# A change to a kernel

A Trainium2 kernel in raw Bass. Each change is traced through the code before it is run; then its result is given, and at the end why.

## The inputs

From the reference program:

~~~python
kernel_name = 'mk_decoder_preln_d2_seqx_r8_a07fb5'
~~~

The reference program's inputs, by name, type and shape:

~~~text
x: float32 [1, 1024, 128]
ctx_768: float32 [1, 6404, 96]
L0_attn_w_q: float32 [128, 128]
L0_attn_w_k: float32 [128, 128]
L0_attn_w_v: float32 [128, 128]
L0_attn_w_o: float32 [128, 128]
L0_xattn_wq: float32 [128, 128]
L0_xattn_bq: float32 [128]
L0_xattn_wk: float32 [96, 128]
L0_xattn_bk: float32 [128]
L0_xattn_wv: float32 [96, 128]
L0_xattn_bv: float32 [128]
L0_xattn_wo: float32 [128, 128]
L0_xattn_bo: float32 [128]
L0_ffn_rw1: float32 [128, 512]
L0_ffn_rb1: float32 [512]
L0_ffn_rw2: float32 [512, 8]
L0_ffn_rb2: float32 [8]
L0_ffn_W1: float32 [8, 128, 512]
L0_ffn_b1: float32 [8, 512]
L0_ffn_W2: float32 [8, 512, 128]
L0_ffn_b2: float32 [8, 128]
L1_attn_Wq: float32 [128, 128]
L1_attn_bq: float32 [128]
L1_attn_Wdown: float32 [128, 32]
L1_attn_bdown: float32 [32]
L1_attn_Wup: float32 [32, 256]
L1_attn_bup: float32 [256]
L1_attn_Wout: float32 [128, 128]
L1_attn_bout: float32 [128]
L1_xattn_w_q: float32 [128, 1024]
L1_xattn_w_kv: float32 [96, 2048]
L1_xattn_w_out: float32 [1024, 128]
L1_xattn_b_out: float32 [128]
L1_ffn_Wg: float32 [128, 8]
L1_ffn_bg: float32 [8]
L1_ffn_W1: float32 [8, 128, 512]
L1_ffn_W2: float32 [8, 512, 128]
L1_ffn_W3: float32 [8, 128, 512]
~~~

## The kernel

This version passes the check below. Parts that the changes do not touch are left out, as marked.

~~~python
from contextlib import ExitStack
import numpy as np
import concourse.bass as bass
from concourse import mybir
from concourse.alu_op_type import AluOpType as ALU
F32, BF16, F32R = mybir.dt.float32, mybir.dt.bfloat16, mybir.dt.float32r
ACT = mybir.ActivationFunctionType
AX = mybir.AxisListType.X
P = 128
T, D = 1024, 128
TT = T // P
HALF = 512
HALVES = T // HALF
HEADS, DH = 16, D // 16
NCTX, DC = 6404, 96
KT = -(-NCTX // P)
NPAD = KT * P
LAST_ROWS = NCTX - (KT - 1) * P
EPS = 1e-5
MASKED = -1e30
GROUP = 4
GROUPS = HEADS // GROUP
PARTS = 3
ONE_ROW = PARTS * 32
DH2 = 64
FF, FC, EXPERTS = 512, 4, 8
LATENT = 32
class Mem:
    def __init__(self, nc, stack, prefix):
        self.nc, self.stack, self.prefix, self.sems = nc, stack, prefix, []
        stack.callback(self.zero_semaphores)
    def zero_semaphores(self):
        if self.sems:
            self.nc.clear_and_free_semaphores(self.sems)
            self.nc.all_engine_barrier()
    def sb(self, name, shape, dtype=F32):
        return self.stack.enter_context(self.nc.sbuf_tensor(f"{self.prefix}_{name}", shape, dtype))
    def sem(self, name):
        self.sems.append(self.nc.alloc_semaphore(name=f"{self.prefix}_{name}"))
        return self.sems[-1]
def chained(engine, sem):
    count = [0]
    def step(instruction):
        count[0] += 1
        instruction.then_inc(sem, 1)
        engine.wait_ge(sem, count[0])
    return step
def flat(t):
    return t.rearrange("p a b -> p (a b)")
# ... lines 50 to 77 left out
        def _(pool):
            pool.memset(power[:, :], -0.5).then_inc(power_set, 1)
            pool.wait_ge(power_set, 1)
            pool.wait_ge(var_ready, 1)
            pool.tensor_tensor(rstd[:, :], var[:, :], power[:, :], ALU.pow).then_inc(rstd_ready, 1)
        @block.tensor
        def _(pe):
            pe.wait_ge(xn_ready, 1)
            for t in range(TT):
                i = pe.transpose(PS[:, t // 4, (t % 4) * P:(t % 4 + 1) * P], xn[:, t, :], ident[:, :])
                if t % 4 == 3:
                    i.then_inc(turned, 1)
        @block.scalar
        def _(act):
            act.wait_ge(turned, 2)
            act.activation(xnT[:, HALF:T], PS[:, 1, :], ACT.Copy).then_inc(copied, 1)
def project_small_heads(nc, name, m, PS, keysT, krows, nkeys, wk, wv, qsrcT, wq, bq, kparts, qparts, Vall):
# ... lines 95 to 97 left out
    with ExitStack() as stack:
# ... lines 99 to 127 left out
        def _(act):
            for n, (kind, c, w) in enumerate(fills):
                act.wait_ge(filled, n + 1)
                if n >= 2:
                    act.wait_ge(part3, n - 1)
                    act.wait_ge(out[n % 2], 16 * PARTS * (n // 2))
                act.activation(biased[:, n % 2, 0:w], PS[:, n % 2, 0:w], ACT.Identity,
                               bias=bq if kind == "q" and bq is not None else 0.0).then_inc(biased_ok, 1)
                act.wait_ge(biased_ok, n + 1)
                act.activation(parts[:, n % 2, 0, 0:w], biased[:, n % 2, 0:w], ACT.Copy).then_inc(part1, 1)
                act.wait_ge(rest1, n + 1)
                act.activation(parts[:, n % 2, 1, 0:w], rest[:, n % 2, 0:w], ACT.Copy).then_inc(part2, 1)
# ... lines 140 to 155 left out
        def _(pool):
            pool.memset(Vall[:, 0:ntiles, :, DH:DH + 1], 1.0).then_inc(ones_set, 1)
            if nkeys % P:
                pool.wait_ge(ones_set, 1)
                pool.memset(Vall[:, ntiles - 1, :, DH:DH + 1], 0.0).then_inc(ones_set, 1)
                pool.wait_ge(ones_set, 2)
                pool.memset(Vall[0:nkeys % P, ntiles - 1, :, DH:DH + 1], 1.0).then_inc(ones_set, 1)
        @block.sync
        def _(sp):
            for n, (kind, c, w) in enumerate(fills):
                sp.wait_ge(part3, n + 1)
                dst = qparts if kind == "q" else kparts
                for j in range(PARTS):
                    sp.dma_start(dst[j, :, c:c + w], parts[:, n % 2, j, 0:w]).then_inc(out[n % 2], 16)
            for b in range(2):
                sp.wait_ge(out[b], 16 * PARTS * ((len(fills) - b + 1) // 2))
def attend_small_heads(nc, name, PS, ident, identb, ones_col, nkeys, kparts, qparts, Vall, O, causal=None):
# ... lines 173 to 175 left out
    WIDE = 4 * HALF
# ... lines 177 to 183 left out
    NMAX, NEXP = len(max_chunks), GROUP * ntiles
    def halves(kt):
        return [hf for hf in range(HALVES) if not causal or kt * P < (hf + 1) * HALF]
    last_tile = [max(kt for kt in range(ntiles) if hf in halves(kt)) for hf in range(HALVES)]
    LOADS = 2 * PARTS * PARTS
    PSf = PS[:, :, :].rearrange("p a b -> p (a b)")
    with ExitStack() as stack:
# ... lines 191 to 202 left out
        scored, exped, pv_done, out_copied, out_turned, inverted, normed = (
            m.sem("scored"), m.sem("exped"), m.sem("pv_done"), m.sem("out_copied"), m.sem("out_turned"),
            m.sem("inverted"), m.sem("normed"))
        block = stack.enter_context(nc.Block())
        ZEROS = 5
        @block.gpsimd
        def _(pool):
            pool.memset(Kst[:, :, :], 0.0).then_inc(zeroed, 1)
            pool.memset(Qst[:, :, :], 0.0).then_inc(zeroed, 1)
            pool.memset(Vst[:, :, :, :], 0.0).then_inc(zeroed, 1)
            pool.memset(prob[:, :, :], 0.0).then_inc(zeroed, 1)
            pool.wait_ge(zeroed, 4)
            pool.memset(Kst[ONE_ROW:ONE_ROW + 1, :, 0:nkeys], 1.0).then_inc(zeroed, 1)
            pool.wait_ge(zeroed, ZEROS)
            with pool.Fori(0, GROUPS) as g:
                pool.tensor_copy(Vst[:, :, :, 0:DH + 1],
                                 Vall[:, 0:ntiles, bass.ds(g * GROUP, GROUP), :]).then_inc(staged, 1)
                pool.wait_ge(pv_done, (g + 1) * ntiles)
        @block.sync
        def _(sp):
            sp.wait_ge(zeroed, ZEROS)
            def load(rows):
                for j in range(PARTS):
                    for i in range(PARTS):
                        r = 32 * j + 8 * i
                        for part, stack_, src in ((j, Kst, kparts), (i, Qst, qparts)):
                            w = npad if stack_ is Kst else T
                            sp.dma_start(stack_[r:r + DH, :, 0:w], src[part, rows, 0:w].rearrange(
                                "(h d) n -> d h n", d=DH)).then_inc(loaded, 16)
# ... lines 232 to 236 left out
        def _(pe):
            pe.wait_ge(zeroed, ZEROS)
            with pe.Fori(0, GROUPS) as g:
# ... lines 240 to 261 left out
                pe.wait_ge(staged, g + 1)
                def weigh(kt):
                    pe.wait_ge(exped, g * NEXP + GROUP * (kt + 1))
                    for hf in halves(kt):
                        for j in range(GROUP):
                            i = pe.matmul(PS[32 * j:32 * j + 32, 6 + hf, :], Vst[:, kt, j, :],
                                          prob[:, (kt % 2) * GROUP + j, hf * HALF:(hf + 1) * HALF],
                                          start=(kt == 0), stop=(kt == last_tile[hf]), tile_position=(0, 32 * j))
                    i.then_inc(pv_done, 1)
                for kt in range(ntiles):
                    for j in range(GROUP):
# ... lines 273 to 295 left out
        def _(act):
            act.wait_ge(zeroed, ZEROS)
            with act.Fori(0, GROUPS) as g:
# ... lines 299 to 302 left out
                for kt in range(ntiles):
                    for j in range(GROUP):
                        n = kt * GROUP + j
                        act.wait_ge(scored, g * NEXP + (n + 1))
                        if j == 0 and kt >= 2:
                            act.wait_ge(pv_done, g * ntiles + (kt - 1))
                        h0 = halves(kt)[0]
                        b = 2 * (n % 3)
                        act.activation(prob[:, (kt % 2) * GROUP + j, h0 * HALF:T],
                                       PSf[:, (b + h0) * HALF:(b + HALVES) * HALF], ACT.Exp,
                                       scale=scale).then_inc(exped, 1)
                act.wait_ge(pv_done, (g + 1) * ntiles)
                act.activation(heads_out[:, :], PSf[:, 6 * HALF:8 * HALF], ACT.Copy).then_inc(out_copied, 1)
        @block.vector
        def _(dve):
            with dve.Fori(0, GROUPS) as g:
                for c, (j, qt, k0, w, piece) in enumerate(max_chunks):
                    dve.wait_ge(max_scored, g * NMAX + (c + 1))
                    at = (c % 2) * WIDE
                    dve.tensor_reduce(top_piece[:, j * TT + qt, piece:piece + 1], PSf[:, at:at + w], AX,
                                      ALU.max).then_inc(max_reduced, 1)
                dve.wait_ge(max_reduced, (g + 1) * NMAX)
                dve.tensor_reduce(top[:, :], top_piece[:, :, :], AX, ALU.max).then_inc(top_ready, 1)
                for j in (2, 3):
                    dve.wait_ge(top_turned, g * GROUP + (j + 1))
# ... lines 328 to 337 left out
def attend_context_heads(nc, name, PS, ident, kparts, qparts, Vall, O):
    scale = 1.0 / float(np.sqrt(DH))
    WIDE = 4 * HALF
    CHUNK = 4
    NCH = -(-KT // CHUNK)
    NEXP = GROUP * KT
    first_items = [(j, qt, k0, min(WIDE, NCTX - k0), k0 // WIDE)
                   for j in range(GROUP) for qt in range(TT) for k0 in range(0, NCTX, WIDE)]
    FIRST_PIECES = -(-NCTX // WIDE)
    items = [(c, j, qt) for c in range(NCH) for j in range(GROUP) for qt in range(TT)]
    NMAX, NFIRST = len(items), len(first_items)
    BEHIND = 5
    PER_STEP = 8
    ORDER = ("max", 0, "max", "max", 1, "max", "half 0", "max", 2, "max", "half 1", "max", 3, "max")
    plan, taken = [], 0
    for kt in range(KT):
# ... lines 354 to 356 left out
        plan.append(items[taken - n:taken])
    left = items[taken:]
    def width(c):
        return min(CHUNK * P, NCTX - c * CHUNK * P)
    def loads_of(c, n):
        return n * ((NCH + 1 - c % 2) // 2) + (c // 2 + 1)
    PSf = PS[:, :, :].rearrange("p a b -> p (a b)")
    with ExitStack() as stack:
# ... lines 365 to 378 left out
        q_moved = m.sem("q_moved")
        scored, exped, pv_done, out_copied, out_turned, inverted, normed = (
            m.sem("scored"), m.sem("exped"), m.sem("pv_done"), m.sem("out_copied"), m.sem("out_turned"),
            m.sem("inverted"), m.sem("normed"))
        block = stack.enter_context(nc.Block())
        ZEROS = 5
        @block.gpsimd
        def _(pool):
            pool.memset(Kst[:, :, :], 0.0).then_inc(zeroed, 1)
            pool.memset(Qnext[:, :, :], 0.0).then_inc(zeroed, 1)
            pool.memset(Vst[:, :, :, :], 0.0).then_inc(zeroed, 1)
            pool.wait_ge(zeroed, 4)
            pool.memset(Kst[ONE_ROW:ONE_ROW + 1, :, 0:NCTX], 1.0).then_inc(zeroed, 1)
            pool.wait_ge(zeroed, ZEROS)
            with pool.Fori(0, GROUPS) as g:
                pool.tensor_copy(Vst[:, :, :, 0:DH + 1],
                                 Vall[:, 0:KT, bass.ds(g * GROUP, GROUP), :]).then_inc(staged, 1)
                pool.wait_ge(pv_done, (g + 1) * KT)
        @block.sync
        def _(sp):
            def load(stack_, src, rows, cols, done):
                for j in range(PARTS):
                    for i in range(PARTS):
                        r = 32 * j + 8 * i
                        part = j if stack_ is Kst else i
                        sp.dma_start(stack_[r:r + DH, :, cols], src[part, rows, cols].rearrange(
                            "(h d) n -> d h n", d=DH)).then_inc(done, 16)
# ... lines 406 to 408 left out
            with sp.Fori(0, GROUPS - 1) as g:
# ... lines 410 to 412 left out
                for c in range(NCH):
                    end = min(KT, (c + 1) * CHUNK)
                    sp.wait_ge(scored, g * NEXP + GROUP * end)
                    load(Kst, kparts, rows, slice(c * CHUNK * P, end * P), chunk_loaded[c % 2])
        @block.tensor
        def _(pe):
            LOADS = 16 * PARTS * PARTS
            def turn(n):
                pe.wait_ge(top_ready, n)
                for j in range(GROUP):
                    if j >= 2:
                        pe.wait_ge(top_negated, (n - 1) * GROUP + (j - 1))
                    for t in range(TT):
                        at = (j % 2) * T + t * P
                        i = pe.matmul(PSf[ONE_ROW:ONE_ROW + 1, at:at + P], top[:, j * TT + t:j * TT + t + 1],
                                      ident[:, :], start=True, stop=True, tile_position=(0, ONE_ROW))
                    i.then_inc(top_turned, 1)
            def group(g, last):
                done = [0]
                def take_max(item):
# ... lines 433 to 435 left out
                    if n == 0:
                        pe.wait_ge(q_loaded, (g + 2) * LOADS)
                        pe.wait_ge(normed, g + 1)
                    if j == 0 and qt == 0:
                        pe.wait_ge(chunk_loaded[c % 2], loads_of(c, g) * LOADS)
                    if n >= 2:
# ... lines 442 to 445 left out
                def score(kt, j):
                    n = kt * GROUP + j
                    if n >= 2:
                        pe.wait_ge(exped, g * NEXP + (n - 1))
                    for hf in range(HALVES):
                        i = pe.matmul(PS[:, 2 * (n % 2) + hf, :], Kst[:, j, kt * P:(kt + 1) * P],
                                      Qst[:, j, hf * HALF:(hf + 1) * HALF], start=True, stop=True)
                    i.then_inc(scored, 1)
                def weigh(kt, hf):
                    if hf == 0:
                        pe.wait_ge(exped, g * NEXP + GROUP * (kt + 1))
                    for j in range(GROUP):
                        i = pe.matmul(PS[32 * j:32 * j + 32, 4 + hf, :], Vst[:, kt, j, :],
                                      prob[:, (kt % 2) * GROUP + j, hf * HALF:(hf + 1) * HALF],
                                      start=(kt == 0), stop=(kt == KT - 1), tile_position=(0, 32 * j))
                    if hf == 1:
                        i.then_inc(pv_done, 1)
                pe.wait_ge(top_negated, (g + 1) * GROUP)
                pe.wait_ge(staged, g + 1)
                for kt in range(KT):
                    todo = [] if last else list(plan[kt])
                    for what in ORDER:
                        if what == "max":
                            if todo:
                                take_max(todo.pop(0))
                        elif isinstance(what, int):
                            score(kt, what)
                        elif kt >= 1:
                            weigh(kt - 1, int(what[-1]))
                todo = [] if last else list(left)
                for item in todo[:4]:
                    take_max(item)
                weigh(KT - 1, 0)
                weigh(KT - 1, 1)
                for item in todo[4:]:
                    take_max(item)
                if not last:
                    turn(g + 2)
                pe.wait_ge(out_copied, g + 1)
                if last:
                    pe.wait_ge(normed, g + 1)
                for t in range(TT):
# ... lines 488 to 507 left out
        def _(act):
            def move(n):
                act.wait_ge(q_loaded, n * (16 * PARTS * PARTS))
                for j in range(GROUP):
                    act.activation(Qst[:, j, :], Qnext[:, j, :], ACT.Copy).then_inc(q_moved, 1)
            def negate(n):
                act.wait_ge(q_moved, n * GROUP)
                for j in range(0, GROUP, 2):
                    act.wait_ge(top_turned, (n - 1) * GROUP + (j + 1))
                    if j >= 2:
                        act.wait_ge(top_negated, (n - 1) * GROUP + j)
                    act.activation(Qst[ONE_ROW:ONE_ROW + 1, j, :], PSf[ONE_ROW:ONE_ROW + 1, 0:T],
                                   ACT.Copy, scale=-1.0).then_inc(top_negated, 1)
            def group(g, last):
                for kt in range(KT):
                    for j in range(GROUP):
                        n = kt * GROUP + j
                        act.wait_ge(scored, g * NEXP + (n + 1))
                        if j == 0 and kt >= 2:
                            act.wait_ge(pv_done, g * KT + (kt - 1))
                        act.activation(prob[:, (kt % 2) * GROUP + j, :],
                                       PSf[:, (n % 2) * T:(n % 2 + 1) * T], ACT.Exp, scale=scale).then_inc(exped, 1)
                act.wait_ge(pv_done, (g + 1) * KT)
                act.activation(heads_out[:, :], PSf[:, 4 * HALF:6 * HALF], ACT.Copy).then_inc(out_copied, 1)
                if not last:
                    move(g + 2)
                    negate(g + 2)
# ... lines 535 to 541 left out
        def _(dve):
            def negate(n):
                dve.wait_ge(q_moved, n * GROUP)
                for j in range(1, GROUP, 2):
                    dve.wait_ge(top_turned, (n - 1) * GROUP + (j + 1))
                    dve.wait_ge(top_negated, (n - 1) * GROUP + j)
                    dve.tensor_scalar(Qst[ONE_ROW:ONE_ROW + 1, j, :], PSf[ONE_ROW:ONE_ROW + 1, T:2 * T],
                                      -1.0, None, ALU.mult).then_inc(top_negated, 1)
            def finish(g):
                dve.wait_ge(out_turned, g + 1)
                turned = PSf[:, 6 * HALF:8 * HALF].rearrange("p (t j c) -> p t j c", t=TT, j=GROUP)
                dve.reciprocal(inv[:, :, :], turned[:, :, :, DH:DH + 1].rearrange("p t j c -> p t (j c)")
                               ).then_inc(inverted, 1)
                dve.wait_ge(inverted, g + 1)
                rows = slice(g * 32, g * 32 + 32) if isinstance(g, int) else bass.ds(g * 32, 32)
                dve.tensor_tensor(O[:, :, rows].rearrange("p t (j d) -> p t j d", d=DH),
                                  turned[:, :, :, 0:DH], inv[:, :, :].unsqueeze(3).to_broadcast([P, TT, GROUP, DH]),
                                  ALU.mult).then_inc(normed, 1)
            dve.memset(Qst[:, :, :], 0.0).then_inc(zeroed, 1)
            for n, (j, qt, k0, w, piece) in enumerate(first_items):
                dve.wait_ge(first_scored, n + 1)
                at = (n % 2) * WIDE
                dve.tensor_reduce(top_piece[:, j * TT + qt, piece:piece + 1], PSf[:, at:at + w], AX,
                                  ALU.max).then_inc(first_reduced, 1)
            dve.wait_ge(first_reduced, NFIRST)
            dve.tensor_reduce(top[:, :], top_piece[:, :, 0:FIRST_PIECES], AX, ALU.max).then_inc(top_ready, 1)
            negate(1)
            dve.memset(inv[:, :, :], 1.0).then_inc(normed, 1)
            with dve.Fori(0, GROUPS - 1) as g:
                for n, (c, j, qt) in enumerate(items):
                    dve.wait_ge(max_scored, g * NMAX + (n + 1))
                    dve.tensor_reduce(top_piece[:, j * TT + qt, c:c + 1], PS[:, 6 + n % 2, 0:width(c)], AX,
                                      ALU.max).then_inc(max_reduced, 1)
                dve.wait_ge(max_reduced, (g + 1) * NMAX)
                dve.tensor_reduce(top[:, :], top_piece[:, :, :], AX, ALU.max).then_inc(top_ready, 1)
                negate(g + 2)
                finish(g)
            finish(GROUPS - 1)
def project_out(nc, name, PS, O, x, w, bias_row, ones_row, ident):
    with ExitStack() as stack:
        m = Mem(nc, stack, name)
        OT = m.sb("OT", [P, T])
# ... lines 584 to 586 left out
        def _(pe):
            for t in range(TT):
                i = pe.transpose(PS[:, t // 4, (t % 4) * P:(t % 4 + 1) * P], O[:, t, :], ident[:, :])
                if t % 4 == 3:
                    i.then_inc(turned, 1)
            pe.wait_ge(copied, 2)
            for t in range(TT):
                at = PS[:, 2 + t // 4, (t % 4) * P:(t % 4 + 1) * P]
                i = pe.matmul(at, OT[:, t * P:(t + 1) * P], w, start=True, stop=bias_row is None)
                if bias_row is not None:
                    i = pe.matmul(at, ones_row, bias_row, start=False, stop=True)
            i.then_inc(summed, 1)
        @block.scalar
        def _(act):
            for b in range(2):
                act.wait_ge(turned, b + 1)
                act.activation(OT[:, b * HALF:(b + 1) * HALF], PS[:, b, :], ACT.Copy).then_inc(copied, 1)
        @block.vector
        def _(dve):
            dve.wait_ge(summed, 1)
            dve.tensor_tensor(flat(x[:, :, :]), flat(x[:, :, :]), flat(PS[:, 2:4, :]), ALU.add).then_inc(added, 1)
def attend_over_heads(nc, name, PS, xnT, O, A, ones_row):
    HQ = DH // 2
    with ExitStack() as stack:
# ... lines 611 to 630 left out
        def _(sp):
            for dst, src in ((wq[:, :], A["mla_wq"]), (wdown[:, :], A["mla_wdown"]), (wup[:, :], A["mla_wup"]),
                             (bq[:, :], A["mla_bq"]), (bdown[:, :], A["mla_bdown"]), (trig[:, :, :, :], A["trig"])):
                sp.dma_start(dst, src).then_inc(loaded, 16)
# ... lines 635 to 666 left out
        def rope(engine, step, dst, src, a, b, done):
            cos = trig[:, 0, :, :].unsqueeze(2).to_broadcast([P, TT, HEADS, HQ])
            sin = trig[:, 1, :, :].unsqueeze(2).to_broadcast([P, TT, HEADS, HQ])
            x1, x2 = src[:, :, :, 0:HQ], src[:, :, :, HQ:DH]
            step(engine.tensor_tensor(a, x1, cos, ALU.mult))
            step(engine.tensor_tensor(b, x2, sin, ALU.mult))
            step(engine.tensor_tensor(dst[:, :, :, 0:HQ], a, b, ALU.subtract))
            step(engine.tensor_tensor(a, x1, sin, ALU.mult))
            step(engine.tensor_tensor(b, x2, cos, ALU.mult))
            engine.tensor_tensor(dst[:, :, :, HQ:DH], a, b, ALU.add).then_inc(done, 1)
# ... lines 677 to 701 left out
        def _(dve):
# ... lines 703 to 715 left out
            totr = total[:, :, :].rearrange("p t h -> p (t h)")
            step(dve.tensor_reduce(topr, rows, AX, ALU.max))
            dve.tensor_tensor(rows, rows, topr.unsqueeze(2).to_broadcast([P, TT * HEADS, HEADS]),
                              ALU.subtract).then_inc(shifted, 1)
# ... lines 720 to 723 left out
                              ALU.mult).then_inc(divided, 1)
            for n in range(TT, 2 * TT):
                dve.wait_ge(multiplied, n + 1)
                dve.tensor_reduce(O[:, n - TT, :], prod[:, n % 2, :].rearrange("p (a g) -> p a g", g=HEADS), AX,
                                  ALU.add).then_inc(reduced, 1)
def attend_wide_heads(nc, name, PS, ident, ctxT, xnT, x, O, A, ones_row):
    scale = DH2 ** -0.5
    KF = -(-NPAD // HALF)
    VF = -(-KT // 4)
    MF = -(-NCTX // HALF)
    PAIRS = HEADS // 2
    finish = [("y", k) for k in range(TT // 2)]
    prepare = [("q", hf) for hf in range(HALVES)] + [("k", 0)]
    for f in range(KF):
        prepare += [("k", f + 1)] if f + 1 < KF else []
        prepare += [("m", qt, f) for qt in range(TT)]
    first = prepare + [("next v", 0)]
    def plan_of(last):
        spread = finish + ([] if last else prepare)
        plan = []
        for kt in range(KT):
            items = [("v", f) for f in range(1, VF) if kt == max(1, 4 * f - 3)]
            if kt == 4 * VF - 3 and not last:
                items.append(("next v", 0))
            end = -(-len(spread) * (kt + 1) // STEPS)
            plan.append(items + spread[min(len(spread), -(-len(spread) * kt // STEPS)):min(len(spread), end)])
        return plan
    STEPS = KT - 1
    plans = {last: plan_of(last) for last in (False, True)}
    orders = {last: [item for items in plans[last] for item in items] for last in (False, True)}
    copies_of = {"q": 2, "k": 1, "v": 1, "next v": 1, "m": 0, "y": 0}
    def copies_to(order, i):
        return sum(copies_of[item[0]] for item in order[:i])
    NFIRST, NSIDE = len(first), len(orders[False])
    CFIRST, COPIES = copies_to(first, NFIRST), copies_to(orders[False], NSIDE)
    PSf = PS[:, :, :].rearrange("p a b -> p (a b)")
    SIDE = 6
    with ExitStack() as stack:
        m = Mem(nc, stack, name)
        kA, kB = m.sb("kA", [P, 2, NPAD], F32R), m.sb("kB", [P, 2, NPAD], F32R)
        qA, qB = m.sb("qA", [P, 2, T], F32R), m.sb("qB", [P, 2, T], F32R)
        vals = m.sb("vals", [P, 2, 4, 2 * DH2], F32R)
        wk, wq, wv = m.sb("wk", [DC, 2, P]), m.sb("wq", [P, 2, P]), m.sb("wv", [DC, 2, P])
        wo, bo, ones_col = m.sb("wo", [P, 2, D]), m.sb("bo", [1, D]), m.sb("ones_col", [P, 1])
        prob, prob_sum = m.sb("prob", [P, 2, T]), m.sb("prob_sum", [P, 2, T])
        prob_hi, prob_lo = m.sb("prob_hi", [P, 2, T], F32R), m.sb("prob_lo", [P, 2, T], F32R)
        top_piece, top = m.sb("top_piece", [P, TT, MF]), m.sb("top", [P, TT])
        head_out = flat(O[:, :, :])
        inv, scaled = m.sb("inv", [P, 2, 1]), m.sb("scaled", [P, 2, D])
        zeroed, bo_loaded = m.sem("zeroed"), m.sem("bo_loaded")
        wv_loaded = [m.sem("wv_loaded0"), m.sem("wv_loaded1")]
        w_loaded, wo_loaded = [m.sem("w_loaded0"), m.sem("w_loaded1")], [m.sem("wo_loaded0"), m.sem("wo_loaded1")]
        high_ready, low_ready, summed = m.sem("high_ready"), m.sem("low_ready"), m.sem("summed")
        side_filled, side_copied, side_freed = m.sem("side_filled"), m.sem("side_copied"), m.sem("side_freed")
        top_ready, top_turned, top_negated = m.sem("top_ready"), m.sem("top_turned"), m.sem("top_negated")
        scored, exped, pv_done, out_copied = m.sem("scored"), m.sem("exped"), m.sem("pv_done"), m.sem("out_copied")
        inverted, multiplied, added = m.sem("inverted"), m.sem("multiplied"), m.sem("added")
        bias_summed, bias_added = m.sem("bias_summed"), m.sem("bias_added")
        block = stack.enter_context(nc.Block())
        def side_base(h):
            return h * NSIDE + NFIRST
        def copies_base(h):
            return h * COPIES + CFIRST
        def buffer(u, kt):
            return (u * KT + kt) % 2
        def value_slot(item, u):
            return ((u + (item[0] == "next v")) * VF + item[1]) % 2
        @block.gpsimd
        def _(pool):
            for n, (at, value) in enumerate((
                    (kB[DH2:P, :, :].bitcast(F32), 0.0), (qB[DH2:P, :, :].bitcast(F32), 0.0),
                    (kB[DH2:DH2 + 1, :, 0:NCTX].bitcast(F32), 1.0), (ones_col[:, :], 1.0),
                    (head_out, 0.0))):
                pool.memset(at, value).then_inc(zeroed, 1)
                pool.wait_ge(zeroed, n + 1)
# ... lines 799 to 814 left out
        def _(sp):
            def load_head(head, u):
                sp.dma_start(wk[:, u, :].unsqueeze(1), A["x1_wk"][:, head, :]).then_inc(w_loaded[u], 16)
                sp.dma_start(wq[:, u, :].unsqueeze(1), A["x1_wq"][:, head, :]).then_inc(w_loaded[u], 16)
            def load_out(head, u):
                sp.dma_start(wo[:, u, :].unsqueeze(1), A["x1_wo"][:, head, :]).then_inc(wo_loaded[u], 16)
            def load_values(cols, u):
                sp.dma_start(wv[:, u, :], A["x1_wv"][:, cols]).then_inc(wv_loaded[u], 16)
# ... lines 823 to 829 left out
            used = orders[False].index(("k", KF - 1)) + 1
            values_used = orders[False].index(("v", VF - 1)) + 1
            with sp.Fori(0, PAIRS - 1) as p:
                for u in range(2):
# ... lines 834 to 842 left out
        def _(pe):
# ... lines 844 to 873 left out
            def turn(n):
                pe.wait_ge(top_ready, n)
                for t in range(TT):
                    i = pe.matmul(PSf[DH2:DH2 + 1, SIDE * HALF + t * P:SIDE * HALF + (t + 1) * P], top[:, t:t + 1],
                                  ident[:, :], start=True, stop=True, tile_position=(0, DH2))
                i.then_inc(top_turned, 1)
            def head(p, u, h, last):
                v = 1 - u
                plan, order = plans[last], orders[last]
                done = [0]
                pe.wait_ge(top_negated, h + 1)
                pe.wait_ge(wo_loaded[u], (p + 1) * 16)
                pe.wait_ge(wv_loaded[u], (p + 1) * 16)
                if not last:
                    pe.wait_ge(w_loaded[v], (p + 1 + u) * 32)
                    pe.wait_ge(wv_loaded[v], (p + 1 + u) * 16)
                def take(item):
                    if item == ("y", 0):
                        pe.wait_ge(out_copied, h + 1)
                        pe.wait_ge(summed, h * KT + 2)
                    side(item, done[0], side_base(h), v)
                    done[0] += 1
                def score(kt, hf):
                    at = PS[:, 2 * (kt % 2) + hf, :]
                    pe.matmul(at, kA[:, u, kt * P:(kt + 1) * P], qA[:, u, hf * HALF:(hf + 1) * HALF],
                              start=True, stop=False)
                    return pe.matmul(at, kB[:, u, kt * P:(kt + 1) * P], qB[:, u, hf * HALF:(hf + 1) * HALF],
                                     start=False, stop=True)
                def weigh(kt, part):
                    f, b = kt // 4, buffer(u, kt)
                    for hf in range(HALVES):
                        i = pe.matmul(PS[:, 4 + hf, :], vals[:, value_slot(("v", f), u), kt % 4, :],
                                      part[:, b, hf * HALF:(hf + 1) * HALF],
                                      start=(kt == 0 and part is prob_hi), stop=(kt == KT - 1 and part is prob_lo))
                    return i
                def weigh_high(kt):
                    pe.wait_ge(high_ready, h * KT + (kt + 1))
                    if kt == 0:
                        pe.wait_ge(out_copied, h + 1)
                        pe.wait_ge(side_freed, side_base(h))
                    elif kt % 4 == 0:
                        pe.wait_ge(side_freed, side_base(h) + (order.index(("v", kt // 4)) + 1))
                    weigh(kt, prob_hi)
                def weigh_low(kt):
                    pe.wait_ge(low_ready, h * KT + (kt + 1))
                    weigh(kt, prob_lo).then_inc(pv_done, 1)
                for kt in range(KT):
                    items = list(plan[kt])
                    if kt >= 2:
                        pe.wait_ge(exped, h * KT + (kt - 1))
                    for hf in range(HALVES):
                        i = score(kt, hf)
                        if hf == 1:
                            i.then_inc(scored, 1)
                        if items:
                            take(items.pop(0))
                    if kt >= 1:
                        weigh_high(kt - 1)
                        weigh_low(kt - 1)
                    for item in items:
                        take(item)
                weigh_high(KT - 1)
                if not last:
                    turn(h + 2)
                weigh_low(KT - 1)
            pe.wait_ge(zeroed, 5)
            pe.wait_ge(bo_loaded, 16)
            pe.wait_ge(w_loaded[0], 32)
            pe.wait_ge(wv_loaded[0], 16)
            for i, item in enumerate(first):
                side(item, i, 0, 0)
            turn(1)
            def pair(p, last):
                for u in range(2):
                    head(p, u, p * 2 + u, last and u == 1)
            with pe.Fori(0, PAIRS - 1) as p:
                pair(p, False)
            pair(PAIRS - 1, True)
            pe.wait_ge(out_copied, HEADS + 1)
            pe.wait_ge(summed, HEADS * KT + 2)
            pe.wait_ge(wo_loaded[0], (PAIRS + 1) * 16)
            for i, item in enumerate(finish):
                if i < 2:
                    pe.wait_ge(side_freed, side_base(HEADS - 1) + len(orders[True]))
# ... lines 958 to 962 left out
        def _(act):
            def side(item, i, h, v):
                if not copies_of[item[0]]:
                    return
                bank = SIDE + i % 2
# ... lines 968 to 976 left out
                else:
                    f = item[1]
                    k = min(4, KT - 4 * f)
                    if h is not None and f != 1:
                        act.wait_ge(pv_done, h * KT + (4 * f - 4 if f else 4 * VF - 4))
                    act.activation(vals[:, value_slot(item, 1 - v), 0:k, 0:DH2],
                                   PS[:, bank, 0:k * P].rearrange("p (t c) -> p t c", t=k)[:, :, 0:DH2],
                                   ACT.Copy).then_inc(side_copied, 1)
            def negate(n, v):
                act.wait_ge(top_turned, n)
                act.activation(qB[DH2:DH2 + 1, v, :], PSf[DH2:DH2 + 1, SIDE * HALF:(SIDE + 2) * HALF], ACT.Copy,
                               scale=-1.0).then_inc(top_negated, 1)
            def head(p, u, h, last):
                plan = plans[last]
                done = 0
                for kt in range(KT):
                    for item in plan[kt][:2]:
                        side(item, done, h, 1 - u)
                        done += 1
                    act.wait_ge(scored, h * KT + (kt + 1))
                    if kt >= 2:
                        act.wait_ge(pv_done, h * KT + (kt - 1))
                    at, b = PSf[:, 2 * (kt % 2) * HALF:(2 * (kt % 2) + 2) * HALF], buffer(u, kt)
                    act.activation(prob_hi[:, b, :], at, ACT.Exp, scale=scale).then_inc(high_ready, 1)
                    act.wait_ge(summed, h * KT + (kt + 1))
                    act.activation(prob[:, b, :], at, ACT.Exp, scale=scale).then_inc(exped, 1)
                    for item in plan[kt][2:]:
                        side(item, done, h, 1 - u)
                        done += 1
                if not last:
                    negate(h + 2, 1 - u)
                act.wait_ge(pv_done, (h + 1) * KT)
                act.activation(head_out, PSf[:, 4 * HALF:6 * HALF], ACT.Copy).then_inc(out_copied, 1)
            act.wait_ge(zeroed, 5)
            act.wait_ge(out_copied, 1)
            for i, item in enumerate(first):
                side(item, i, None, 0)
            negate(1, 0)
            def pair(p, last):
                for u in range(2):
                    head(p, u, p * 2 + u, last and u == 1)
            with act.Fori(0, PAIRS - 1) as p:
                pair(p, False)
            pair(PAIRS - 1, True)
        @block.vector
        def _(dve):
            def side(item, i, base, copied, outputs, v):
# ... lines 1024 to 1041 left out
                elif item[0] == "m":
                    qt, f = item[1], item[2]
                    w = min(HALF, NCTX - f * HALF)
                    dve.wait_ge(side_filled, base + (i + 1))
                    dve.tensor_reduce(top_piece[:, qt, f:f + 1], PS[:, bank, 0:w], AX, ALU.max).then_inc(side_freed, 1)
                else:
                    k = item[1]
                    y = PS[:, bank, 0:2 * (D + 1)].rearrange("p (u c) -> p u c", u=2)
                    dve.wait_ge(side_filled, base + (i + 1))
                    dve.reciprocal(inv[:, :, :], y[:, :, D:D + 1]).then_inc(inverted, 1)
                    dve.wait_ge(inverted, outputs + (k + 1))
                    dve.tensor_tensor(scaled[:, :, :], y[:, :, 0:D], inv[:, :, :].to_broadcast([P, 2, D]),
                                      ALU.mult).then_inc(side_freed, 1)
                    dve.wait_ge(side_freed, base + (i + 1))
                    dve.tensor_tensor(x[:, 2 * k:2 * k + 2, :], x[:, 2 * k:2 * k + 2, :], scaled[:, :, :],
                                      ALU.add).then_inc(added, 1)
                    dve.wait_ge(added, outputs + (k + 1))
            def maximum(freed):
                dve.wait_ge(side_freed, freed)
                dve.tensor_reduce(top[:, :], top_piece[:, :, :], AX, ALU.max).then_inc(top_ready, 1)
            dve.wait_ge(out_copied, 1)
            for i, item in enumerate(first):
                side(item, i, 0, copies_to(first, i + 1), None, 0)
            maximum(NFIRST)
            def low(h, u, kt):
                b = buffer(u, kt)
                dve.wait_ge(exped, h * KT + (kt + 1))
                dve.tensor_tensor(prob_lo[:, b, :], prob[:, b, :], prob_hi[:, b, :].bitcast(F32),
                                  ALU.subtract).then_inc(low_ready, 1)
            def pair(p, last):
                for u in range(2):
                    h = p * 2 + u
                    end = last and u == 1
                    done = 0
                    for kt in range(KT):
                        for item in plans[end][kt][:2] + [None] + plans[end][kt][2:]:
                            if item is None:
                                if kt >= 1:
                                    low(h, u, kt - 1)
                                continue
                            side(item, done, side_base(h), copies_base(h) + copies_to(orders[end], done + 1),
                                 h * len(finish), 1 - u)
                            done += 1
                    if not end:
                        maximum(side_base(h) + NSIDE)
                    low(h, u, KT - 1)
            with dve.Fori(0, PAIRS - 1) as p:
                pair(p, False)
            pair(PAIRS - 1, True)
            for i, item in enumerate(finish):
                side(item, i, side_base(HEADS - 1) + len(orders[True]), None, HEADS * len(finish), 1)
            dve.wait_ge(bias_summed, 1)
            dve.tensor_tensor(flat(x[:, :, :]), flat(x[:, :, :]), flat(PS[:, 0:2, :]), ALU.add).then_inc(bias_added, 1)
def experts(nc, name, PS, ident, xn, xnT, x, A, ones_row, second):
    W = 3
    with ExitStack() as stack:
        m = Mem(nc, stack, name)
        bias_g = m.sb("bias_g", [1, EXPERTS])
        wg = m.sb("wg", [P, FC, EXPERTS])
        if not second:
            rw1, rb1 = m.sb("rw1", [P, FF]), m.sb("rb1", [P, FC])
            b1, b2 = m.sb("b1", [P, 2, FC]), m.sb("b2", [1, EXPERTS, D])
# ... lines 1104 to 1122 left out
        FILLS = FC * HALVES
# ... lines 1124 to 1133 left out
            def load(e, u):
                sp.dma_start(w1[:, u, :].unsqueeze(1), A[name + "_w1"][:, e, :]).then_inc(w_loaded[u], 16)
                sp.dma_start(w2[:, u, :, :].unsqueeze(1), A[name + "_w2"][:, e, :, :]).then_inc(w_loaded[u], 16)
                if second:
                    sp.dma_start(w3[:, u, :].unsqueeze(1), A[name + "_w3"][:, e, :]).then_inc(w_loaded[u], 16)
                else:
                    sp.dma_start(b1[:, u, :].unsqueeze(1), A[name + "_b1"][:, e, :]).then_inc(w_loaded[u], 16)
# ... lines 1141 to 1147 left out
        def _(pool):
            for e in range(EXPERTS):
                pool.memset(order[:, :, e:e + 1], float(EXPERTS - e)).then_inc(order_set, 1)
        @block.tensor
        def _(pe):
            pe.wait_ge(small, 16 * n_small)
            if not second:
                for n in range(FILLS):
                    c, hf = n // HALVES, n % HALVES
# ... lines 1157 to 1169 left out
            with pe.Fori(0, EXPERTS // 2) as i2:
                for u in range(2):
# ... lines 1172 to 1192 left out
                    for t in range(TT):
                        at = PS[:, 4 + t // 4, (t % 4) * P:(t % 4 + 1) * P]
                        for c in range(FC):
                            i = pe.matmul(at, hid[:, c, t * P:(t + 1) * P], w2[:, u, c, :], start=(c == 0),
                                          stop=second and c == FC - 1)
                        if not second:
                            i = pe.matmul(at, ones_row, b2[:, bass.ds(e, 1), :].rearrange("k a n -> k (a n)"),
                                          start=False, stop=True)
# ... lines 1201 to 1203 left out
        def _(act):
            if not second:
                act.wait_ge(small, 16 * n_small)
                for n in range(FILLS):
# ... lines 1208 to 1213 left out
            with act.Fori(0, EXPERTS // 2) as i2:
                for u in range(2):
                    e = i2 * 2 + u
                    if not second:
                        act.wait_ge(w_loaded[u], (i2 + 1) * (16 * W))
                    if second:
# ... lines 1220 to 1232 left out
        def _(dve):
            step = chained(dve, chain)
            full = [P, TT, EXPERTS]
            def wide(a):
                return a[:, :].unsqueeze(2).to_broadcast(full)
# ... lines 1238 to 1240 left out
            for top, hot in ((m1, hot1), (m2, hot2)):
                step(dve.tensor_reduce(top[:, :], sc[:, :, :], AX, ALU.max))
                step(dve.tensor_tensor(key[:, :, :], sc[:, :, :], wide(top), ALU.is_equal))
                step(dve.tensor_tensor(key[:, :, :], key[:, :, :], order[:, :, :], ALU.mult))
                step(dve.tensor_reduce(kmax[:, :], key[:, :, :], AX, ALU.max))
                step(dve.tensor_tensor(hot[:, :, :], order[:, :, :], wide(kmax), ALU.is_equal))
                if hot is hot1:
# ... lines 1248 to 1282 left out
def decoder(nc, A, out):
    with ExitStack() as stack:
        m = Mem(nc, stack, "k")
        PS = stack.enter_context(nc.psum_tensor("PS", [P, 8, HALF], F32))
        x, xn, xnT = m.sb("x", [P, TT, D]), m.sb("xn", [P, TT, D]), m.sb("xnT", [P, T])
        O = m.sb("O", [P, TT, D])
# ... lines 1289 to 1292 left out
        kparts = nc.dram_tensor("kparts", (PARTS, P, NPAD), BF16, kind="Internal").ap()
        qparts = nc.dram_tensor("qparts", (PARTS, P, T), BF16, kind="Internal").ap()
        kparts0 = nc.dram_tensor("kparts0", (PARTS, P, T), BF16, kind="Internal").ap()
        qparts0 = nc.dram_tensor("qparts0", (PARTS, P, T), BF16, kind="Internal").ap()
# ... lines 1297 to 1306 left out
                def _(sp):
                    sp.dma_start(x[:, :, :], A["x"].rearrange("(t p) d -> p t d", p=P)).then_inc(loaded, 16)
                    sp.dma_start(w[:, :, :], A["self_w"]).then_inc(loaded, 16)
                    sp.dma_start(ctxT[:, :], A["ctxT"]).then_inc(loaded, 16)
                    sp.wait_ge(loaded, 48)
# ... lines 1312 to 1343 left out
                def _(sp):
                    for dst, src in ((w[:, :, :], "x0_w"), (wkv[:, :, :], "x0_wkv"), (bq[:, :], "x0_bq"),
                                     (bo[:, :], "x0_bo")):
                        sp.dma_start(dst, A[src]).then_inc(loaded, 16)
                    sp.wait_ge(loaded, 64)
# ... lines 1349 to 1364 left out
                def _(sp):
                    sp.dma_start(wout[:, :], A["mla_wout"]).then_inc(loaded, 16)
                    sp.dma_start(bout[:, :], A["mla_bout"]).then_inc(loaded, 16)
                    sp.wait_ge(loaded, 32)
# ... lines 1369 to 1374 left out
        with ExitStack() as s1:
            b = Mem(nc, s1, "end")
            stored = b.sem("stored")
            block = s1.enter_context(nc.Block())
            @block.sync
            def _(sp):
                sp.dma_start(out.rearrange("o (t p) d -> p (o t) d", p=P), x[:, :, :]).then_inc(stored, 16)
                sp.wait_ge(stored, 16)
def layouts(i):
    def arr(n):
        return np.asarray(i[n])
    def rows(a, c):
        return a.reshape(c, P, -1).transpose(1, 0, 2)
# ... lines 1388 to 1393 left out
    def twice(w):
        w = w.reshape(w.shape[0], HEADS, DH2)
        return np.concatenate([np.concatenate([w, w], axis=2), z((w.shape[0], 1, 2 * DH2), np.float32)], axis=1)
# ... lines 1397 to 1421 left out
def kernel(**inputs):
# ... lines 1423 to 1426 left out
    for name, a in layouts(inputs).items():
        a = np.ascontiguousarray(a)
        arrays[f"in_{name}"] = a
        A[name] = nc.dram_tensor(f"in_{name}", a.shape, mybir.dt.from_np(a.dtype), kind="ExternalInput").ap()
    out = nc.dram_tensor("out_x", (1, T, D), F32, kind="ExternalOutput").ap()
# ... lines 1432 to 1435 left out
~~~

## The check

Each version is built for the chip and then run in the instruction-level simulator with its race detector on. The run must end, and the outputs must be finite and agree with the reference within bounds. A version can fail by a data race, a semaphore race, a deadlock, NaN or inf, wrong values, a read of memory that it has not written, or a refusal by the build. The simulator fills memory that was never written with NaN and refuses most reads of bytes that still belong to an earlier tile. The race detector takes semaphore waits and drains, with what follows from them, as order. Queue order serves between TensorE's matmuls and transposes, except in the row-tile case below; on another engine it does not order a compute instruction's write after an earlier compute instruction's read, whatever the distance. It also counts as data races, when nothing orders them, two engines on one PSUM bank and 32-partition quadrant, reads included; two matmuls from different row tiles of one tiling mode into one bank and quadrant; and two Pool instructions in which different Q7 cores both read or both write the same 16 partitions, the cores being counted from each operand's start partition. A wait on an engine's compute instruction covers its earlier compute instructions. Most reads of SBUF or PSUM bytes last written under another tensor's name are refused, padding included.

## Change 1, to the kernel above

~~~diff
--- before.py
+++ after.py
@@ -742,8 +742,8 @@
         spread = finish + ([] if last else prepare)
         plan = []
         for kt in range(KT):
-            items = [("v", f) for f in range(1, VF) if kt == max(1, 4 * f - 3)]
-            if kt == 4 * VF - 3 and not last:
+            items = [("v", f) for f in range(1, VF) if kt == 4 * f - 2]
+            if kt == 4 * VF - 2 and not last:
                 items.append(("next v", 0))
             end = -(-len(spread) * (kt + 1) // STEPS)
             plan.append(items + spread[min(len(spread), -(-len(spread) * kt // STEPS)):min(len(spread), end)])
@@ -774,6 +774,7 @@
         wv_loaded = [m.sem("wv_loaded0"), m.sem("wv_loaded1")]
         w_loaded, wo_loaded = [m.sem("w_loaded0"), m.sem("w_loaded1")], [m.sem("wo_loaded0"), m.sem("wo_loaded1")]
         high_ready, low_ready, summed = m.sem("high_ready"), m.sem("low_ready"), m.sem("summed")
+        high_used = m.sem("high_used")
         side_filled, side_copied, side_freed = m.sem("side_filled"), m.sem("side_copied"), m.sem("side_freed")
         top_ready, top_turned, top_negated = m.sem("top_ready"), m.sem("top_turned"), m.sem("top_negated")
         scored, exped, pv_done, out_copied = m.sem("scored"), m.sem("exped"), m.sem("pv_done"), m.sem("out_copied")
@@ -913,7 +914,7 @@
                         pe.wait_ge(side_freed, side_base(h))
                     elif kt % 4 == 0:
                         pe.wait_ge(side_freed, side_base(h) + (order.index(("v", kt // 4)) + 1))
-                    weigh(kt, prob_hi)
+                    weigh(kt, prob_hi).then_inc(high_used, 1)
                 def weigh_low(kt):
                     pe.wait_ge(low_ready, h * KT + (kt + 1))
                     weigh(kt, prob_lo).then_inc(pv_done, 1)
@@ -929,10 +930,12 @@
                             take(items.pop(0))
                     if kt >= 1:
                         weigh_high(kt - 1)
-                        weigh_low(kt - 1)
                     for item in items:
                         take(item)
+                    if kt >= 2:
+                        weigh_low(kt - 2)
                 weigh_high(KT - 1)
+                weigh_low(KT - 2)
                 if not last:
                     turn(h + 2)
                 weigh_low(KT - 1)
@@ -995,7 +998,8 @@
                         done += 1
                     act.wait_ge(scored, h * KT + (kt + 1))
                     if kt >= 2:
-                        act.wait_ge(pv_done, h * KT + (kt - 1))
+                        act.wait_ge(high_used, h * KT + (kt - 1))
+                        act.wait_ge(low_ready, h * KT + (kt - 1))
                     at, b = PSf[:, 2 * (kt % 2) * HALF:(2 * (kt % 2) + 2) * HALF], buffer(u, kt)
                     act.activation(prob_hi[:, b, :], at, ACT.Exp, scale=scale).then_inc(high_ready, 1)
                     act.wait_ge(summed, h * KT + (kt + 1))
@@ -1066,6 +1070,8 @@
             def low(h, u, kt):
                 b = buffer(u, kt)
                 dve.wait_ge(exped, h * KT + (kt + 1))
+                if kt >= 2:
+                    dve.wait_ge(pv_done, h * KT + (kt - 1))
                 dve.tensor_tensor(prob_lo[:, b, :], prob[:, b, :], prob_hi[:, b, :].bitcast(F32),
                                   ALU.subtract).then_inc(low_ready, 1)
             def pair(p, last):
@@ -1074,7 +1080,8 @@
                     end = last and u == 1
                     done = 0
                     for kt in range(KT):
-                        for item in plans[end][kt][:2] + [None] + plans[end][kt][2:]:
+                        items = plans[end][kt]
+                        for item in items[:2] + [None] + items[2:]:
                             if item is None:
                                 if kt >= 1:
                                     low(h, u, kt - 1)
~~~

### Trace

1. Diff in order.
- `plan_of`: `("v", f)` moves from kt = max(1, 4f-3) to 4f-2, and `("next v", 0)` from 4·VF-3 to 4·VF-2. This touches `vals` slots, side banks 6 and 7, and the indices in `orders`.
- One new semaphore, `high_used`.
- PE: `weigh_high` increments `high_used`; `weigh_low(kt-2)` now runs at the end of iteration kt, with `weigh_low(KT - 2)` added after the loop. Banks 4 and 5.
- ACT: the wait on `pv_done` becomes waits on `high_used` and `low_ready`, before `prob_hi` and `prob` are written.
- DVE: `low` gains a `pv_done` wait for `prob_lo`; `items` is only a local name.

2. Constants: KT = ceil(6404/128) = 51, VF = KF = MF = 13, STEPS = 50. `prepare` holds 2+1+12+104 = 119 items, and with 4 "y" items `spread` has 123. New v positions: f=1 at 2, f=2 at 6, f=12 at 46; "next v" at 50, inside `range(51)`. Is any item lost? The spread slice at kt=49 ends at 123 and at kt=50 it is empty, so plan[50] is just `("next v", 0)`. Each f falls once. NSIDE and COPIES keep their values, and `used`, `values_used` and `order.index` are recomputed from the same list, so all engines agree.

3. Counts on PE. In-loop highs are 0..49 (iterations 1..50), then 50: 51 `high_used` increments per head. In-loop lows are 0..48 (iterations 2..50), then 49 and 50: 51 `pv_done` increments. The base h·51 therefore holds for both. The start flag is on high(0), the first matmul of the group in iteration 1; the stop is on low(50), still the last issued. Highs and lows interleave differently but add into the same banks 4 and 5, each with one open group. The Trainium skill says MATMULs complete in program order, so the accumulation is complete at the final `pv_done`.

4. `prob_hi` overwrite. `buffer` is (u·51+kt)%2: it alternates through head changes too (u=0, kt=50 gives 0; u=1, kt=0 gives 1). At kt the old data is tile kt-2. Its readers are `weigh_high(kt-2)` and DVE `low(kt-2)`. `act.wait_ge(high_used, h * KT + (kt - 1))` counts highs 0..kt-2, and `low_ready` at the same value counts lows 0..kt-2 from DVE. At kt=2 both waits want h·51+1; at kt=50, h·51+49. For kt 0 and 1 the previous head's `act.wait_ge(pv_done, (h + 1) * KT)` precedes, and low(50) on PE follows every high. Covered.

5. `prob` overwrite. DVE's read is covered by that same `low_ready` wait. The remaining consumer is behind `act.wait_ge(summed, h * KT + (kt + 1))`; the Pool body is left out, but this wait is unchanged. Did the removed `pv_done` wait order Pool as well? Nothing in PE's printed path to `pv_done` of tile kt-2 waits for Pool's sum of that tile, apart from the head's earlier counts, so no visible Pool order is lost.

6. `prob_lo` overwrite by DVE. The reader is `weigh_low(kt-2)`. `dve.wait_ge(pv_done, h * KT + (kt - 1))` counts lows 0..kt-2. For kt 0 and 1, `exped` of the new head comes from ACT after its wait for all 51 lows of the old head, so order follows transitively. This is the access ACT's old wait protected; the wait moved to the engine that writes.

7. `vals` slots. v f reuses the slot of f-2, whose last tile is 4f-5. ACT waits for `pv_done` 4f-4, lows 0..4f-5, and the highs lie before them on PE. For f=2 that is 4, for f=12 it is 44. "next v" with u=0 takes slot 13%2 = 1, held by f=11, tiles 44..47; the wait is 48. For f=1 no wait is made: at u=1 its slot is 14%2 = 0, as the previous head's f=12, tiles 48..50, and ACT waited for all lows at the end of that head. DVE's part of a v item lies in `side`, partly left out. First use: `weigh_high(4f)` runs in iteration 4f+1 behind `side_freed`, after the item in iteration 4f-2. Head change: `side_freed >= side_base(h)` precedes high(0). All ordered.

8. Does the later low create a cycle? ACT's v at kt=4f-2 needs low(4f-5), issued at PE iteration 4f-3, one earlier. For f=2, ACT at kt=6 needs low(3), issued in iteration 5; that needs `low_ready` 4, made by DVE in its iteration 4. v sits first in its list, hence in `[:2]`, and PE reaches its fill before weighing. For "next v", ACT at 50 needs low(47), PE iteration 49. No loop there.

9. General iteration kt. PE high(kt-1) needs ACT's first exp of kt-1, which needs high(kt-3) (PE iteration kt-2) and DVE low(kt-3) (DVE iteration kt-2). DVE low(kt-1) needs exped of kt-1 and PE low(kt-3), issued in PE iteration kt-1. PE's remaining items in kt-1 come before that low; they may need ACT's and DVE's remaining items of kt-1. DVE reaches those after low(kt-2), which needs only PE low(kt-4) from iteration kt-2; ACT reaches them after exps of kt-1, which need `low_ready` kt-2. Every edge steps back an iteration or down a list in matching order. The waits inside `side` on PE are left out; its list order is still the same on all three engines.

10. Tail. DVE: next v, low(49) (needs lows 0..47), `maximum`, low(50) (needs lows 0..48, the last issued in iteration 50). PE: high(50), low(49), `turn` (needs `maximum`, which follows low(49)), low(50). ACT: exps of 50, `negate` after `turn`, then `pv_done`. No crossing: `maximum` needs next v freed, filled in PE iteration 50 before any of these. In the last head there is no turn, and low(49) then low(50) still match DVE. `turn` writes banks 6 and 7 after all items are freed, since `maximum` waits for `side_base(h) + NSIDE`.

11. Score banks: `score(kt)` waits for `exped` kt-1, tile kt-2; at a new head low(50) waited for `low_ready` 51, which follows `exped` 51. SP reload lines are partly left out; `values_used` follows the moved index. Semaphore: `high_used` is incremented by PE alone and waited with ≥; `Mem` clears it with the rest.

12. Weighing: no fault found. The riskiest new access is DVE's write of `prob_lo` while PE lags a tile further; the `pv_done` wait in `low` closes it, and the write of `prob_hi` is closed by `high_used` and `low_ready`. Residual doubt lies in the unseen `side`, Pool and SP lines. The forecast is a pass.

Verdict before the run: it passes the check (chance of passing: 89 in 100).

### Result

The version passed the check.

## Why change 1 passed

A near version failed with a data race:

~~~text
RaceCondition: Single-core race (core 0)
WRITE(att2_prob_hi) without proper synchronization with prior op READ(att2_prob_hi) which is DVE instruction #1841, but this WRITE is only synchronized with DVE instructions through #1840.
Prior Instruction I-18606 : DVE TensorTensor wait:S[att2_exped]>=R[DVE_tmp_18603] out=[dt.float32r@att2_prob_lo_set:[[2048, 128], [1, 1024]]] in=[dt.float32@att2_prob_set:[[2048, 128], [1, 1024]], dt.float32@att2_prob_hi_set:[[2048, 128], [1, 1024]]] op=AluOpType.subtract  update:S[att2_low_ready]++1
[cut]
~~~

From that version to this one:

~~~diff
--- before.py
+++ after.py
@@ -1000,4 +1000,5 @@
                     if kt >= 2:
                         act.wait_ge(high_used, h * KT + (kt - 1))
+                        act.wait_ge(low_ready, h * KT + (kt - 1))
                     at, b = PSf[:, 2 * (kt % 2) * HALF:(2 * (kt % 2) + 2) * HALF], buffer(u, kt)
                     act.activation(prob_hi[:, b, :], at, ACT.Exp, scale=scale).then_inc(high_ready, 1)
~~~

The easiest place to break is ACT's overwrite of `prob_hi` two tiles later. That slot has two readers in the printed code: PE in `weigh_high(kt-2)`, and DVE in `low`, which subtracts `prob_hi[:, b, :].bitcast(F32)`.

The old `pv_done` wait covered both, because `weigh_low` increments `pv_done` only after waiting for `low_ready`. The replacement `high_used` counts only `weigh_high`, which waits for `high_ready` and says nothing about DVE's read.

The near version had only `high_used`. Its message names the pair: a write of `att2_prob_hi` against DVE instruction #1841, the subtraction that updates `att2_low_ready`, with the write ordered only through #1840. The one line that differs, `act.wait_ge(low_ready, h * KT + (kt - 1))`, counts lows 0 to kt-2 and so orders that read. At kt=2 it asks for h·51+1, at kt=50 for h·51+49.

Another displaced protection, for `prob_lo` against PE's delayed read, is now `dve.wait_ge(pv_done, h * KT + (kt - 1))` in `low`; removing it is not run.

The rule comes from the check and the message: a write on these engines needs order by a wait or a drain after every earlier reader, here through a count that each reader reaches.

On a chip. No chip run of this version is shown, and a pass in the simulator leaves that open.

The trace in hindsight. The forecast was right. Step 4 decided it: it names both readers of `prob_hi` and closes each with its own wait, and the near run confirms the `low_ready` half.

Step 5 stands. `weigh_low` does wait for `low_ready`, which follows `exped`, which follows ACT's wait for `summed` h·51+(kt-1). But ACT passes that wait before it writes `prob` of tile kt-2, so it can only be one of the earlier counts that the step excepts. Which Pool tile that count means is left out.

Step 9 is false in "needs only PE low(kt-4)": `low(kt-2)` also waits for `exped` at h·51+(kt-1).

That does not change the outcome. Steps 5, 7, 9 and 11 rested partly on left-out Pool, `side` or SP lines; the pass settles those doubts for the simulator.

To carry over. When a wait on a late semaphore is replaced by one on an earlier event, list every reader the old wait covered through its chain, here PE and DVE on `prob_hi`, and find a wait for each.
